# A change to a kernel

A Trainium2 kernel in raw Bass. Each change is traced through the code before it is run; then its result is given, and at the end why.

## The inputs

From the reference program:

~~~python
kernel_name = 'mk_perceiver_d2_seqx_r8_9d4441'
~~~

The reference program's inputs, by name, type and shape:

~~~text
x: float32 [128, 32, 128]
ctx_1024: float32 [128, 257, 128]
L0_xattn_Wk: float32 [128, 128]
L0_xattn_Wv: float32 [128, 128]
L0_xattn_bv: float32 [128]
L0_xattn_Wq: float32 [128, 128]
L0_xattn_bq: float32 [128]
L0_xattn_Wo: float32 [128, 128]
L0_xattn_bo: float32 [128]
L0_attn_Wq: float32 [128, 128]
L0_attn_bq: float32 [128]
L0_attn_Wk: float32 [128, 128]
L0_attn_bk: float32 [128]
L0_attn_Wv: float32 [128, 128]
L0_attn_bv: float32 [128]
L0_attn_Wpos: float32 [128, 128]
L0_attn_Wf: float32 [128, 128]
L0_attn_bf: float32 [128]
L0_attn_u: float32 [16, 8]
L0_attn_v: float32 [16, 8]
L0_attn_gamma: float32 [128]
L0_attn_beta: float32 [128]
L0_ffn_Wg: float32 [128, 8]
L0_ffn_alpha: float32 [8]
L0_ffn_ln_w: float32 [8, 128]
L0_ffn_ln_b: float32 [8, 128]
L0_ffn_fc1_w: float32 [8, 128, 512]
L0_ffn_fc1_b: float32 [8, 512]
L0_ffn_fc2_w: float32 [8, 512, 128]
L0_ffn_fc2_b: float32 [8, 128]
L1_xattn_Wq: float32 [128, 128]
L1_xattn_Wk: float32 [128, 128]
L1_xattn_Wv: float32 [128, 128]
L1_xattn_Wo: float32 [128, 128]
L1_xattn_bo: float32 [128]
L1_attn_w_q: float32 [128, 128]
L1_attn_w_k: float32 [128, 32]
L1_attn_w_v: float32 [128, 32]
L1_attn_w_o: float32 [128, 128]
L1_attn_norm_w: float32 [128]
L1_ffn_router_w: float32 [8, 128]
L1_ffn_w1: float32 [8, 128, 512]
L1_ffn_w2: float32 [8, 512, 128]
~~~

## The kernel

This version passes the check below. Parts that the changes do not touch are left out, as marked.

~~~python
from contextlib import ExitStack
import numpy as np
import concourse.bass as bass
from concourse import mybir
from concourse.alu_op_type import AluOpType as ALU
F32 = mybir.dt.float32
I32 = mybir.dt.int32
U32 = mybir.dt.uint32
ACT = mybir.ActivationFunctionType
AX = mybir.AxisListType
DS = bass.ds
P = 128
D = 128
SEQS, LEN = 128, 32
CTX = 257
B4 = P // LEN
TILES = SEQS // B4
HALF = TILES // 2
H, HD = 16, 8
G, H4 = 4, 4
KC = 86
CHUNKS = ((0, 86), (86, 86), (172, 85))
E, F, FC = 8, 512, 4
TOPK = 2
# ... lines 25 to 27 left out
WIDTH = D + 1
# ... lines 29 to 34 left out
C_ID, C_M16, C_M4G, C_M4P, C_R4 = 0, 128, 144, 148, 152
C_CAUSAL, C_ROPE, C_PE, C_IOTA = 184, 216, 248, 280
C_TRI, C_ONES = 288, 416
C_JOB, C_BASE = 544, 544 + JOBS
C_DEST, C_PAD = C_BASE + E, C_BASE + E + TOPK * TILES
# ... lines 40 to 46 stand in the diff
    c = np.zeros((P, C_ALL), np.float32)
    p = np.arange(P)
    c[:, C_ID:C_ID + P] = np.eye(P)
    c[p, C_M16 + p // HD] = 1.0
    c[p, C_M4G + (p // HD) % H4] = 1.0
# ... lines 52 to 54 left out
    c[:, C_CAUSAL:C_CAUSAL + LEN] = np.where(j <= i, 0.0, MASKED)
    d = np.arange(HD)
    theta = np.power(np.float32(10000.0), (-2.0 * (d // 2) / HD).astype(np.float32)).astype(np.float32)
    ang = np.arange(LEN, dtype=np.float32)[:, None] * theta[None, :]
# ... lines 59 to 64 stand in the diff
    pe[:, 0::2], pe[:, 1::2] = np.sin(pa), np.cos(pa)
    c[:, C_PE:C_PE + LEN] = pe.T
    c[:, C_IOTA:C_IOTA + E] = np.arange(E)
    c[:, C_TRI:C_TRI + P] = (p[:, None] < p[None, :])
# ... lines 69 to 71 left out
    c[:, C_DEST:C_DEST + TOPK * TILES] = TOPK * p[:, None] + [TOPK * P * t + k for t in range(TILES) for k in range(TOPK)]
    c[:, C_PAD:C_PAD + PADS] = TOPK * TOKENS + P * np.arange(PADS) + p[:, None]
    c[:, C_SECOND:C_SECOND + P] = (p % 32 == 1)[:, None]
    c[:, C_FIRST:C_FIRST + P] = p[:, None] == LEN * (p[None, :] // LEN)
# ... lines 76 to 81 left out
class Tile:
    def __init__(self, step, p, stage, halves=HALF, unroll=2):
        self.half, self.par, self.unroll = step + (p - stage) // unroll, (p - stage) % unroll, unroll
        self.two = self.par % 2
        self.known = isinstance(step, int)
        self.live = not self.known or 0 <= self.half < halves
# ... lines 88 to 90 left out
    def cols(self, width=P):
        return DS(self.n * width, width) if not self.known else slice(self.n * width, (self.n + 1) * width)
    def nth(self, each=1):
        return (self.n + 1) * each
    def nth_of_pair(self, each=1):
        return (self.half + 1) * each
    def past(self, back=1):
        return not self.known or self.n >= back
# ... lines 99 to 102 left out
    def before(self, back=1, each=1):
        return (self.n + 1 - back) * each
def over_tiles(eng, stages, work, halves=HALF, unroll=2):
    if unroll > 2:
        halves = halves * 2 // unroll
    lag = -(-stages // unroll)
    first = lag + 1
    for step in range(first):
        for p in range(unroll):
            work(lambda s, a=step, b=p: Tile(a, b, s, halves, unroll))
    with eng.Fori(first, halves) as step:
        for p in range(unroll):
            work(lambda s, a=step, b=p: Tile(a, b, s, halves, unroll))
    for step in range(halves, halves + lag):
        for p in range(unroll):
            work(lambda s, a=step, b=p: Tile(a, b, s, halves, unroll))
# ... lines 119 to 122 left out
        self.x_new = m.sem(name + "_x_new")
# ... lines 124 to 128 left out
    def dve(self, dve, t):
        m, nc = self.m, self.m.nc
        dve.wait_ge(self.x_new, t.nth())
        nc.vector.memset(m.gate[:, 0:1], 0.0)
        nc.vector.bn_stats(self.bnst[:, t.par, :], m.X[:, t.cols()]).then_inc(self.stats_done, 1)
        dve.wait_ge(self.stats_done, t.nth())
        if t.past(2):
            dve.wait_ge(self.pool_step, t.before(2, self.steps))
        nc.vector.memset(m.gate[:, 1:2], 0.0)
        nc.vector.bn_aggr(self.mv[:, t.par, :], self.bnst[:, t.par, :]).then_inc(self.mv_ready, 1)
# ... lines 139 to 180 left out
def normed(m, out, t, factor):
    return m.nc.vector.tensor_scalar(out, m.X[:, t.cols()], m.MEAN[:, t.cols(1)], factor[:, t.cols(1)],
                                     ALU.subtract, ALU.mult)
# ... lines 184 to 187 left out
def setup_pass(m):
# ... lines 189 to 192 left out
    evac = m.sem("fold_evacuated")
    zeroed = m.sem("setup_zeroed")
    last_done, last_stored = m.sem("setup_last_values"), m.sem("setup_last_stored")
    tail = Tail(m, "setup", [sinks(m, "z")])
# ... lines 197 to 200 left out
    with nc.Block() as block:
        @block.sync
        def _(sp):
# ... lines 204 to 206 left out
            for dst, src in loads:
                sp.dma_start(dst, src).then_inc(loaded, 16)
# ... lines 209 to 212 left out
        def _(pe):
            pe.wait_ge(loaded, 16 * len(loads))
            mm = nc.tensor.matmul
# ... lines 216 to 218 left out
            mm(m.ps[1][:, 0:D], ws["Wv0"][:, :], ws["Wo0T"][:, :], **one).then_inc(folded, 1)
            bias = [("bv0", "Wo0T", 0), ("bv_a", "Wf", 1), (None, None, 2)]
            for n, (vec, wt, row) in enumerate(bias):
                dst = m.ps[2 + n][:, 0:D]
# ... lines 223 to 225 left out
                mm(dst, ones_row, m.rows[0:1, row * D:(row + 1) * D], start=not vec, stop=True).then_inc(folded, 1)
            mm(m.ps[5][:, 0:LEN], ws["Wpos"][:, :], c[:, C_PE:C_PE + LEN], **one).then_inc(folded, 1)
            mm(m.ps[6][:, 0:D], ws["ctx_last"][:, :], ws["WvT_x"][:, :], **one).then_inc(folded, 1)
            mm(m.ps[7][:, 0:SEQS], ws["WkT_x"][:, :], ws["ctx_last"][:, :], **one).then_inc(folded, 1)
        @block.vector
        def _(dve):
            nc.vector.memset(m.ptab[:, :, :], 0.0).then_inc(zeroed, 1)
            tail.dve_all(dve, x_in)
            dve.wait_ge(folded, 7)
            nc.vector.tensor_copy(m.last_values[:, :], m.ps[6][:, 0:D]).then_inc(last_done, 1)
            nc.vector.tensor_copy(m.last_keys[:, :], m.ps[7][:, 0:SEQS]).then_inc(evac, 1)
            dve.wait_ge(zeroed, 1)
            s0 = float(D) ** -0.5
            nc.vector.tensor_scalar(m.M0[:, :], m.ps[0][:, 0:D], 1.0, None, ALU.mult).then_inc(evac, 1)
            nc.vector.tensor_scalar(m.c0[:, :], m.ps[0][:, D:D + 1], s0, None, ALU.mult).then_inc(evac, 1)
            nc.vector.tensor_copy(m.N0[:, :], m.ps[1][:, 0:D]).then_inc(evac, 1)
# ... lines 242 to 250 stand in the diff
        @block.gpsimd
        def _(pool):
            pool.wait_ge(loaded, 16 * len(loads))
            tail.pool_all(pool)
def cross_one_head(m):
# ... lines 256 to 258 left out
    s = {n: m.sem("p1_" + n) for n in (
        "zT_ps", "zT", "q_ps", "q", "scores", "maxed", "probs", "pT_ps", "pT", "o_ps", "o", "oT_ps", "oT", "y_ps",
        "recip", "xb", "z", "z2", "z2T_ps", "z2T", "q2_ps", "q2")}
    gamma, beta = m.colidx["gamma"], m.colidx["beta"]
    tail = Tail(m, "p1", [sinks(m, "ln")])
    ident = m.const[:, C_ID:C_ID + P]
    ps = m.ps
    s0 = float(D) ** -0.5
    with ExitStack() as own, nc.Block() as block:
        sb = lambda n, shape: own.enter_context(nc.sbuf_tensor("p1_" + n, shape, F32))
        ctxT = sb("ctxT", [P, 2, B4, CTX])
        ctxN = sb("ctxN", [KC, 2, B4, 3, D])
        z, o, zT, qT, oT = sb("z", [P, 2, D]), sb("o", [P, 2, D]), sb("zT", [P, 2, P]), sb("qT", [P, 2, P]), sb("oT", [P, 2, P])
        prob = sb("prob", [P, 2, CTX])
        pT = sb("pT", [KC, 2, 3, P])
        xb = sb("xb", [P, 2, D])
        z2, z2T = sb("z2", [P, 2, D]), sb("z2T", [P, 2, P])
        nmax, total, recip = sb("nmax", [P, 2]), sb("total", [P, 4]), sb("recip", [P, 2])
        STAGES = 9
        def bank_read(pe, a, b, read_a, read_b):
            if a.known and not a.live:
                pe.wait_ge(s[read_a], TILES)
# ... lines 281 to 286 left out
            def work(at):
                t = at(0)
                if t.live:
                    if t.past(2):
                        sp.wait_ge(s["scores"], t.before(2))
                    sp.dma_start(ctxT[:, t.par], m.ctxT_dram[:, t.cols(B4 * CTX)].rearrange(
                        "d (b k) -> d b k", k=CTX)).then_inc(ctx_in[t.par], 16)
            over_tiles(sp, 2, work)
        @block.tensor
        def _(pe):
            def work(at):
                t = at(2)
                if t.live:
# ... lines 300 to 303 left out
                    for b in range(B4):
                        last = nc.tensor.matmul(ps[3 + t.par][b * LEN:(b + 1) * LEN, 0:CTX],
# ... lines 306 to 321 left out
                    nc.tensor.matmul(ps[7][:, 0:D], oT[:, t.par, :], m.N0[:, :], start=True, stop=True).then_inc(s["y_ps"], 1)
# ... lines 323 to 327 left out
                    nc.tensor.matmul(ps[2][:, 0:P], m.M0[:, :], zT[:, t.par, :], start=True, stop=True).then_inc(s["q_ps"], 1)
# ... lines 329 to 337 left out
                    nc.tensor.transpose(ps[1][:, 0:P], o[:, t.par, :], ident).then_inc(s["oT_ps"], 1)
# ... lines 339 to 343 left out
                    nc.tensor.transpose(ps[0][:, 0:P], z[:, t.par, :], ident).then_inc(s["zT_ps"], 1)
# ... lines 345 to 435 left out
                    nc.vector.tensor_copy(pT[:KC, t.par, 0:2, :], ps[5][:KC, 0:2 * P]).then_inc(s["pT"], 1)
# ... lines 437 to 454 left out
        def _(pool):
            def work(at):
                t = at(4)
                if t.live:
                    if t.past(2):
                        pool.wait_ge(tail.x_new, t.before(2))
                    nc.gpsimd.tensor_tensor(xb[:, t.par, :], m.X[:, t.cols()], m.b0[:, :], ALU.add).then_inc(s["xb"], 1)
                t = at(6)
                if t.live:
                    tail.pool(pool, t)
                t = at(2)
                if t.live:
                    if t.past(2):
                        pool.wait_ge(s["o_ps"], t.before(2))
                    pool.dma_start(ctxN[:, t.par], m.ctxN_dram[DS(t.n, 1)].rearrange(
                        "a p (b c d) -> p (a b) c d", b=B4, c=3)).then_inc(rows_in[t.par], 16)
            over_tiles(pool, STAGES, work)
def relative_scores(m):
    nc, ps = m.nc, m.ps
    done, moved, stored = m.sem("p3_done"), m.sem("p3_moved"), [m.sem(f"p3_stored{n}") for n in range(4)]
    moved_a = m.sem("p3_moved_a")
    with ExitStack() as own, nc.Block() as block:
        rows = own.enter_context(nc.sbuf_tensor("p3_rows", [P, 4, H * LEN], F32))
        @block.tensor
        def _(pe):
            for i in range(LEN):
# ... lines 481 to 483 left out
                last = nc.tensor.matmul(bank[:, :, 0:i + 1], m.QV[:, i::LEN], m.ptab[:, :, LEN - i:LEN + 1],
                                        start=True, stop=(i == LEN - 1))
                if i < LEN - 1:
                    last = nc.tensor.matmul(bank[:, :, i + 1:LEN], m.QV[:, i + 1::LEN], m.ptab[:, :, 0:LEN - 1 - i],
                                            start=False, stop=True)
                last.then_inc(done, 1)
        @block.vector
        def _(dve):
            for i in range(0, LEN, 2):
                dve.wait_ge(done, i + 1)
                if i >= 4:
                    dve.wait_ge(stored[i % 4], 16 * (i // 4))
                nc.vector.tensor_copy(rows[:, i % 4, :], ps[i % 8][:, :]).then_inc(moved, 1)
        @block.scalar
        def _(act):
            for i in range(1, LEN, 2):
                act.wait_ge(done, i + 1)
                if i >= 4:
                    act.wait_ge(stored[i % 4], 16 * (i // 4))
                nc.scalar.activation(rows[:, i % 4, :], ps[i % 8][:, :], ACT.Copy).then_inc(moved_a, 1)
        @block.sync
# ... lines 505 to 518 stand in the diff
    ident = c[:, C_ID:C_ID + P]
# ... lines 520 to 537 stand in the diff
            wk, wv = m.w["Wk_a"][:, :], m.w["Wv_a"][:, :]
        else:
            wk, wv = m.w["w_k"][:, :], m.w["w_v"][:, :]
# ... lines 541 to 577 stand in the diff
                    pe.wait_ge(s["zT"], t.nth())
# ... lines 579 to 607 stand in the diff
                    pe.wait_ge(s["v"], t.nth(H4))
                    if t.past():
# ... lines 610 to 639 stand in the diff
        def _(act):
            def work(at):
                t = at(1)
                if t.live and relative:
# ... lines 644 to 686 stand in the diff
                    else:
                        nc.scalar.activation(zT4[:, t.par], four, ACT.Copy,
                                             scale=col("norm_w")).then_inc(s["zT"], 1)
                t = at(3)
# ... lines 691 to 699 stand in the diff
                        w = m.w1[:, e * F:(e + 1) * F]
                        nc.scalar.activation(w, w, ACT.Copy, scale=m.ln_w[:, e:e + 1]).then_inc(s["scaled"], 1)
# ... lines 702 to 744 stand in the diff
                    if t.past(2):
# ... lines 746 to 755 stand in the diff
                        dve.wait_ge(s["shifted"], t.before(2))
                    nc.vector.tensor_reduce(mx[:, t.par, :], by_head(score[:, t.par, :]), AX.X,
# ... lines 758 to 798 stand in the diff
                    sc = by_head(score[:, t.par, :])
                    nc.gpsimd.tensor_tensor(sc, sc, mx[:, t.par, :].unsqueeze(2).broadcast_to([P, H, LEN]),
                                            ALU.subtract).then_inc(s["shifted"], 1)
                t = at(6)
                if t.live:
                    tail.pool(pool, t)
                t = at(4)
                if t.live:
                    if t.past(2):
                        pool.wait_ge(tail.x_new, t.before(2))
                    if relative:
                        more = m.bA[:, :]
                    else:
                        pool.wait_ge(s["zres"], t.nth())
                        more = zres[:, t.par, :]
                    nc.gpsimd.tensor_tensor(xb[:, t.par, :], m.X[:, t.cols()], more, ALU.add).then_inc(s["xb"], 1)
# ... lines 815 to 819 left out
def cross_many_heads(m):
    nc, ps, c = m.nc, m.ps, m.const
    LAST = 2 * P
# ... lines 823 to 827 left out
    vl_in = [m.sem("p6_vl_in_a"), m.sem("p6_vl_in_b")]
    experts_in = m.sem("p6_experts_in")
    y_in = [m.sem("p6_y_in_a"), m.sem("p6_y_in_b")]
    tail = Tail(m, "p6", [sinks(m, "z"), sinks(m, "rms")])
    ident = c[:, C_ID:C_ID + P]
    ones, second, first = (c[:, k:k + P] for k in (C_ONES, C_SECOND, C_FIRST))
# ... lines 834 to 839 left out
    with ExitStack() as own, nc.Block() as block:
        sb = lambda n, shape: own.enter_context(nc.sbuf_tensor("p6_" + n, shape, F32))
        ctxT = sb("ctxT", [P, 2, B4, CTX])
        z, zT, oT, xb = (sb(n, [P, 2, P]) for n in ("z", "zT", "oT", "xb"))
        q_all = sb("q_all", [P, 2, B4, H4, LEN])
        kv, vl = sb("kv", [P, B4, 2 * (LAST + 1)]), sb("vl", [P, 2, B4, G, LEN])
        kT = kv[:, :, 0:CTX]
        v = kv[:, :, CTX:CTX + LAST].rearrange("p b (n e) -> p b n e", n=2)
        nm, nmT, p_last = sb("nm", [P, 2, P]), sb("nmT", [P, 2, P]), sb("p_last", [P, B4, P])
        pT, pS = sb("pT", [P, 2, G, 2 * P]), sb("pS", [P, 2, G, P])
        masked = sb("masked", [P, 2, H4, LEN])
        halves, recip = sb("halves", [P, 2, LEN]), sb("recip", [P, LEN])
# ... lines 852 to 858 left out
        def past(t, b, back):
            return t.past_unit(b, back, B4)
        @block.sync
        def _(sp):
            def work(at):
                t = at(0)
                if t.live:
                    if t.past(2):
                        sp.wait_ge(joined.x_new, t.before(2))
                    sp.dma_start(y[:, t.par, :], results[t.cols(), :]).then_inc(y_in[t.par], 16)
                t = at(2)
                if t.live:
                    if t.past(2):
                        sp.wait_ge(s["kv_ps"], t.before(2, B4))
                    sp.dma_start(ctxT[:, t.par], m.ctxT_dram[:, t.cols(B4 * CTX)].rearrange(
                        "d (b k) -> d b k", k=CTX)).then_inc(ctx_in[t.par], 16)
                    if t.past(2):
                        sp.wait_ge(s["sums_ps"], t.before(2, B4))
# ... lines 877 to 887 stand in the diff
            def scores_turned(t, b, following):
                pe.wait_ge(s["mT"], seq(t, b))
                if following.live:
                    pe.wait_ge(s["near_a"], seq(t, b, -1))
# ... lines 892 to 895 left out
                out = [turned_in(b)[g // 2][:, g % 2] for g in range(G)]
                for n in range(2):
                    for g in range(G):
                        rows = slice(32 * g, 32 * g + 32)
                        mm(out[g][:, n * P:(n + 1) * P], kT[rows, b, n * P:(n + 1) * P], q_all[rows, t.par, b],
                           start=True, stop=False, tile_position=(32 * g, 0))
                    for g in range(G):
                        two = slice(32 * g, 32 * g + 2)
                        last = mm(out[g][:, n * P:(n + 1) * P], second[two, :], nmT[two, b % 2, :],
                                  start=False, stop=True, tile_position=(32 * g, 0))
                last.then_inc(s["sT"], 1)
            def misc_read(b, nxt, prev):
                if b == 1 and nxt.live:
                    pe.wait_ge(s["zT"], nxt.nth())
                if b == 2 and nxt.live:
                    pe.wait_ge(s["q"], nxt.nth())
                if b == 3 and prev.live:
                    pe.wait_ge(tail.x_new, prev.nth())
            def weigh(t, b):
                pe.wait_ge(s["exp_b"], seq(t, b))
                pe.wait_ge(s["p_last"], seq(t, b))
                pe.wait_ge(vl_in[t.par], t.nth_of_pair(16 * G))
# ... lines 918 to 932 left out
                for g in range(G):
                    last = mm(out[g], ones[:, 0:32], pS[:, b % 2, g, :],
# ... lines 935 to 992 left out
                        nc.tensor.transpose(misc_ps, z[:, nxt.par, :], ident).then_inc(s["zT_ps"], 1)
# ... lines 994 to 1089 left out
                        nc.vector.tensor_scalar(zT[:, nxt.par, :], misc_ps, s0, None, ALU.mult).then_inc(s["zT"], 1)
# ... lines 1091 to 1147 left out
                        nc.gpsimd.tensor_tensor(xb[:, prev.par, :], m.X[:, prev.cols()], m.bX[:, :], ALU.add).then_inc(s["xb"], 1)
# ... lines 1149 to 1166 left out
def route(m, name, layer):
    nc, ps, c = m.nc, m.ps, m.const
# ... lines 1169 to 1171 left out
    SETS = 4
    scattered = [m.sem(name + f"_scattered{n}") for n in range(SETS)]
    ident = c[:, C_ID:C_ID + P]
    tri, ones = c[:, C_TRI:C_TRI + P], c[:, C_ONES:C_ONES + P]
# ... lines 1176 to 1180 left out
        sb = lambda n, shape, dt=F32: own.enter_context(nc.sbuf_tensor(name + "_" + n, shape, dt))
        z, zT, x = sb("z", [P, 2, P]), sb("zT", [P, 2, P]), sb("x", [P, SETS, TOPK, WIDTH])
        wg = sb("wg", [P, E])
        logits, best, which = sb("logits", [P, 2, E]), sb("best", [P, 2, E]), sb("which", [P, 2, E], U32)
# ... lines 1185 to 1194 left out
        full, before = sb("full", [P, E, TILES]), sb("before", [P, E, E])
# ... lines 1196 to 1221 left out
                    nc.tensor.transpose(ps[t.two][:, 0:P], z[:, t.two, :], ident).then_inc(s["zT_ps"], 1)
# ... lines 1223 to 1392 left out
            def work(at):
                t = at(6)
                if t.live:
                    pool.wait_ge(s["slot"], t.nth())
                    pool.wait_ge(s["x"], t.nth())
                    pool.wait_ge(s["dest"], t.nth())
                    if t.past():
                        pool.wait_ge(s["go"], t.before())
                    nc.gpsimd.tensor_tensor(tiny[:, :], c[:, 0:1], c[:, 0:1], ALU.mult).then_inc(s["go"], 1)
                    for k in range(TOPK):
                        nc.gpsimd.indirect_dma_start(
                            m.xs_dram[:, :], bass.IndirectOffsetOnAxis(ap=slot[:, t.par, k:k + 1], axis=0),
                            x[:, t.par, k, :], None).then_inc(scattered[t.par], 16)
# ... lines 1406 to 1408 left out
def experts(m, name, layer):
    nc, ps = m.nc, m.ps
    s = {n: m.sem(name + "_" + n) for n in ("xT_ps", "xT", "w", "h_ps", "h", "aT", "y_ps", "y", "dest", "go")}
    SETS = 8
# ... lines 1413 to 1417 left out
    ident = m.const[:, C_ID:C_ID + P]
    biased = layer == 0
    with ExitStack() as own, nc.Block() as block:
        sb = lambda n, shape: own.enter_context(nc.sbuf_tensor(name + "_" + n, shape, F32))
# ... lines 1422 to 1434 left out
            def work(at):
                t = at(0)
                if t.live:
                    if t.past(SETS):
                        sp.wait_ge(s["xT_ps"], t.before(SETS))
                        sp.wait_ge(s["dest"], t.before(SETS))
                    row = sp.value_load(m.job_row[0:1, t.cols(1)], min_val=0, max_val=SPARE + (E - 1) * P)
                    sp.dma_start(x[:, t.par, :], m.xs_dram[DS(row, P), :]).then_inc(x_in[t.par], 16)
# ... lines 1443 to 1445 left out
            def work(at):
                t = at(6)
                if t.live:
                    pool.wait_ge(s["y"], t.nth())
                    pool.wait_ge(s["dest"], t.nth())
                    if t.past():
                        pool.wait_ge(s["go"], t.before())
                    nc.gpsimd.tensor_tensor(tiny[:, :], m.const[:, 0:1], m.const[:, 0:1], ALU.mult).then_inc(s["go"], 1)
                    nc.gpsimd.indirect_dma_start(
                        m.ys_dram[:, :], bass.IndirectOffsetOnAxis(ap=dest[:, t.par:t.par + 1], axis=0),
                        y[:, t.par, :], None).then_inc(scattered[t.par], 16)
# ... lines 1457 to 1494 left out
            def work(at):
                t = at(3)
                if t.live:
                    act.wait_ge(s["h" if biased else "h_ps"], t.nth())
                    if t.past(2):
                        act.wait_ge(s["y_ps"], t.before(2))
                    nc.scalar.activation(aT[:, t.two, :], h[:, t.two, :] if biased else ps[2 + t.two][:, :],
                                         gelu).then_inc(s["aT"], 1)
                t = at(1)
                if t.live:
                    act.wait_ge(s["xT_ps"], t.nth())
                    if t.past(2):
                        act.wait_ge(s["h_ps"], t.before(2))
                    nc.scalar.activation(xT[:, t.two, :], ps[t.two][:, 0:P], ACT.Copy).then_inc(s["xT"], 1)
                    act.wait_ge(x_in[t.par], t.nth_of_pair(16))
                    if t.past(SETS):
                        act.wait_ge(scattered[t.par], t.half * 16)
                    nc.scalar.activation(dest[:, t.par:t.par + 1], x[:, t.par, D:D + 1], ACT.Copy).then_inc(s["dest"], 1)
# ... lines 1513 to 1552 left out
    x_new, stored = m.sem(name + "_x_new"), m.sem(name + "_stored")
# ... lines 1554 to 1593 left out
def build(nc, a, out, upto=99):
    m = Chip()
    m.nc = nc
    with ExitStack() as ctx:
# ... lines 1598 to 1606 left out
        sb = lambda name, shape, dt=F32: ctx.enter_context(nc.sbuf_tensor("sb_" + name, shape, dt))
        m.six = ctx.enter_context(nc.psum_tensor("six", [P, 6 * 512], F32))
        m.quad = m.six[:, 0:4 * 512]
        m.ps = [m.six[:, n * 512:(n + 1) * 512] for n in range(6)]
        m.ps += [ctx.enter_context(nc.psum_tensor(f"bank{n}", [P, 512], F32)) for n in range(6, 8)]
        m.X = sb("X", [P, TILES * D])
        m.MEAN, m.RZ, m.RN = sb("MEAN", [P, TILES]), sb("RZ", [P, TILES]), sb("RN", [P, TILES])
        m.const = sb("const", [P, C_ALL])
        m.bnst, m.mv, m.rstd = sb("bnst", [P, 2, 6]), sb("mv", [P, 2, 2]), sb("rstd", [P, 4])
        m.mv_all, m.factor = sb("mv_all", [P, 2 * TILES]), sb("factor", [P, TILES])
# ... lines 1617 to 1619 left out
        m.ptab = sb("ptab", [P, H, 1 + LEN])
        m.QV = sb("QV", [P, TILES * P])
        m.gates = sb("gates", [P, TILES, TOPK])
        m.b1, m.ln_w, m.ln_b = sb("b1", [P, E * FC]), sb("ln_w", [P, E]), sb("ln_b", [P, E])
        m.job_row, m.job_expert = sb("job_row", [P, JOBS], I32), sb("job_expert", [P, AROUND + JOBS + AROUND], I32)
        m.w1, m.w2 = sb("w1", [P, E * F]), sb("w2", [P, E * F])
        m.bias = sb("bias", [P, E * F])
        m.a = a
        m.bqu = sb("bqu", [P, 2])
        m.cols, m.rows = sb("cols", [P, len(COLS)]), sb("rows", [1, 3 * D])
        m.colidx = {n: k for k, n in enumerate(COLS)}
        m.c_bq0 = m.colidx["bq0"]
        m.w = {n: sb("w_" + n, [P, w]) for n, w in WEIGHTS.items()}
        m.setup_loads = [(m.const[:, :], a["const"]), (m.cols[:, :], a["cols"]), (m.rows[:, :], a["rows"])]
# ... lines 1634 to 1640 stand in the diff
        m.last_values = sb("last_values", [SEQS, D])
        m.last_keys = sb("last_keys", [P, SEQS])
        m.out_dram = out.rearrange("(t b) i d -> t (b i) d", b=B4)
        passes = [setup_pass, cross_one_head, relative_scores, relative_attention,
                  experts_one, cross_many_heads, causal_attention, experts_two]
# ... lines 1646 to 1648 left out
COLS = ("bq0", "bv0", "bv_a", "bq_a", "bk_a", "u", "v", "gamma", "beta", "norm_w")
# ... lines 1650 to 1687 left out
~~~

## The check

Each version is built for the chip and then run in the instruction-level simulator with its race detector on. The run must end, and the outputs must be finite and agree with the reference within bounds. A version can fail by a data race, a semaphore race, a deadlock, NaN or inf, wrong values, a read of memory that it has not written, or a refusal by the build. The simulator fills memory that was never written with NaN and refuses most reads of bytes that still belong to an earlier tile.

## Change 1, to the kernel above

~~~diff
--- before.py
+++ after.py
@@ -40,7 +40,8 @@
 C_POW = C_PAD + PADS
 C_Z, C_LN, C_RMS = C_POW + 1, C_POW + 3, C_POW + 5
 C_SECOND = C_POW + 7
-C_FIRST = C_SECOND + P
+C_QROPE = C_SECOND + P
+C_FIRST = C_QROPE + P
 C_FIRST_ROWS = C_FIRST + P
 C_ALL = C_FIRST_ROWS + 1
 def shape_constants():
@@ -59,6 +60,7 @@
     sign = np.where(np.arange(LEN) % 2 == 0, -1.0, 1.0)[:, None]
     rope = (np.cos(ang) + np.sin(ang) * sign).astype(np.float32)
     c[:, C_ROPE:C_ROPE + LEN] = rope.T[p % HD]
+    c[:, C_QROPE:C_QROPE + P] = (c[:, C_M4G:C_M4G + H4, None] * rope.T[p % HD][:, None, :]).reshape(P, P)
     inv = (1.0 / 10000.0 ** (np.arange(0.0, D, 2.0) / D)).astype(np.float32)
     pa = np.arange(LEN, dtype=np.float32)[:, None] * inv[None, :]
     pe = np.zeros((LEN, D), np.float32)
@@ -242,9 +244,10 @@
             for n, dst in enumerate((m.b0, m.bA, m.bX)):
                 nc.vector.tensor_copy(dst[:, :], m.ps[2 + n][:, 0:D]).then_inc(evac, 1)
             nc.vector.tensor_tensor(
-                m.ptab[:, :, 1:1 + LEN],
-                m.ps[5][:, 0:LEN].unsqueeze(1).broadcast_to([P, H, LEN]),
-                c[:, C_M16:C_M16 + H].unsqueeze(2).broadcast_to([P, H, LEN]), ALU.mult).then_inc(evac, 1)
+                m.ptab[:, :, 1:1 + LEN].rearrange("p (h g) j -> p h g j", g=G),
+                m.ps[5][:, 0:LEN].unsqueeze(1).unsqueeze(1).broadcast_to([P, H4, G, LEN]),
+                c[:, C_M16:C_M16 + H].rearrange("p (g h) -> p h g", g=G).unsqueeze(3).broadcast_to(
+                    [P, H4, G, LEN]), ALU.mult).then_inc(evac, 1)
             for k, (a, b) in enumerate(((m.colidx["bq_a"], m.colidx["u"]), (m.colidx["bq_a"], m.colidx["v"]))):
                 nc.vector.tensor_tensor(m.bqu[:, k:k + 1], m.cols[:, a:a + 1], m.cols[:, b:b + 1],
                                         ALU.add).then_inc(evac, 1)
@@ -505,14 +508,19 @@
         def _(sp):
             for i in range(LEN):
                 sp.wait_ge(moved_a if i % 2 else moved, i // 2 + 1)
-                sp.dma_start(m.bd_dram[:, i, :], rows[:, i % 4, :]).then_inc(stored[i % 4], 16)
+                sp.dma_start(m.bd_dram[:, :, i, :], rows[:, i % 4, :].rearrange(
+                    "p (h n) -> p h n", h=H4)).then_inc(stored[i % 4], 16)
             for n in range(4):
                 sp.wait_ge(stored[n], 16 * (LEN // 4))
+def load_expert(m, eng, layer, e, done):
+    part = slice(e * F, (e + 1) * F)
+    eng.dma_start(m.w1[:, part], m.a[f"w1_{layer}"][:, part]).then_inc(done, 16)
+    eng.dma_start(m.w2[:, part], m.a[f"w2_{layer}"][:, part]).then_inc(done, 16)
 def self_attention(m, name, relative):
     nc, ps, c = m.nc, m.ps, m.const
     s = {n: m.sem(name + "_" + n) for n in (
-        "z", "zT_ps", "zT", "qk_ps", "v_ps", "q", "k", "v", "k_dve", "k_pool", "scores", "summed", "maxed",
-        "shifted", "probs", "pT_ps", "pT", "o_ps", "recip", "o", "oT_ps", "oT", "y_ps", "xb", "zres", "ones",
+        "z", "zT_ps", "zT", "qk_ps", "v_ps", "q_sum", "q", "k", "v", "scores", "summed", "maxed",
+        "shifted", "probs", "pT", "o_ps", "recip", "o", "oT_ps", "oT", "y_ps", "xb", "zres", "ones",
         "experts_in", "b1_ps", "scaled")}
     bd_in = [m.sem(name + "_bd_in_a"), m.sem(name + "_bd_in_b")]
     tail = Tail(m, name, [sinks(m, "z")] + ([sinks(m, "ln")] if relative else []))
@@ -520,18 +528,20 @@
     col = lambda n: m.cols[:, m.colidx[n]:m.colidx[n] + 1]
     scale = float(D if relative else HD) ** -0.5
     STAGES = 5
-    BY_DVE = 3 if relative else 2
-    BY_POOL = B4 - BY_DVE
+    quad = m.quad[:, :].rearrange("p (g n) -> p g n", g=G)
+    zT_ps, oT_ps = ps[4][:, 0:P], ps[4][:, P:2 * P]
+    q_ps, k_ps, q2_ps = ps[5][:, 0:P], ps[5][:, P:2 * P], ps[5][:, 2 * P:3 * P]
+    v_ps, o_ps = ps[6], ps[7]
+    y_ps = quad[:, 0, P:2 * P]
     with ExitStack() as own, nc.Block() as block:
         sb = lambda n, shape: own.enter_context(nc.sbuf_tensor(name + "_" + n, shape, F32))
-        z, qT, kT = (sb(n, [P, 2, P]) for n in ("z", "qT", "kT"))
+        z, kT = (sb(n, [P, 2, P]) for n in ("z", "kT"))
+        q_all = sb("q_all", [P, 2, B4, H4, LEN])
         zT4 = sb("zT4", [P, 2, B4, H4, LEN])
-        k_all = sb("k_all", [P, 2, B4, H, LEN])
         v_all = sb("v_all", [P, 2, B4 * G, H4, HD + 1])
         bd = sb("bd", [P, 2, H * LEN])
-        score, prob = sb("score", [P, 2, H * LEN]), sb("prob", [P, 2, H * LEN])
+        score, prob, pT = (sb(n, [P, 2, H * LEN]) for n in ("score", "prob", "pT"))
         mx, recip = sb("mx", [P, 2, H]), sb("recip", [P, 2, H])
-        pT = sb("pT", [P, 2, G, P])
         o, oT, xb, zres = (sb(n, [P, 2, P]) for n in ("o", "oT", "xb", "zres"))
         wq = m.w["Wq_a" if relative else "w_q"][:, :]
         if relative:
@@ -541,37 +551,44 @@
         wo = m.w["Wf" if relative else "w_o"][:, :]
         rope = c[:, C_ROPE:C_ROPE + LEN].unsqueeze(1).broadcast_to([P, B4, LEN])
         by_seq = lambda ap: ap.rearrange("p (b i) -> p b i", i=LEN)
-        by_head = lambda ap: ap.rearrange("p (h j) -> p h j", j=LEN)
+        by_head = lambda ap: ap.rearrange("p (n j) -> p n j", j=LEN)
+        by_group = lambda ap: ap.rearrange("p (b g j) -> p g b j", b=B4, g=G)
         @block.sync
         def _(sp):
+            by_rows = m.bd_dram.rearrange("s h i n -> s (h i) n")
             def work(at):
                 t = at(2)
                 if t.live:
                     if t.past(2):
                         sp.wait_ge(s["summed"], t.before(2))
-                    sp.dma_start(bd[:, t.par, :], m.bd_dram.rearrange("s i n -> (s i) n")[t.cols(), :]
-                                 ).then_inc(bd_in[t.par], 16)
+                    sp.dma_start(bd[:, t.par, :].rearrange("p (b n) -> p b n", b=B4),
+                                 by_rows[t.cols(B4)].rearrange("b p n -> p b n")).then_inc(bd_in[t.par], 16)
+                    if t.known and 1 <= t.n <= E:
+                        load_expert(m, sp, 0, t.n - 1, s["experts_in"])
             if relative:
-                for dst, src in ((m.w1, "w1_0"), (m.w2, "w2_0"), (m.ln_w, "ln_wT"), (m.ln_b, "ln_bT"), (m.b1, "b1_T")):
+                over_tiles(sp, E + 2, work)
+                for dst, src in ((m.ln_w, "ln_wT"), (m.ln_b, "ln_bT"), (m.b1, "b1_T")):
                     sp.dma_start(dst[:, :], m.a[src]).then_inc(s["experts_in"], 16)
                 sp.dma_start(m.bias[:, :].rearrange("p (e f) -> p e f", e=E)[:, :, 0:D],
                              m.a["b2"].rearrange("p (e d) -> p e d", e=E)).then_inc(s["experts_in"], 16)
-                over_tiles(sp, 2, work)
-                sp.wait_ge(s["experts_in"], 16 * 6)
+                sp.wait_ge(s["experts_in"], 16 * (2 * E + 4))
         @block.tensor
         def _(pe):
+            mm = nc.tensor.matmul
             def work(at):
                 t = at(3)
                 if t.live:
                     pe.wait_ge(s["q"], t.nth())
-                    pe.wait_ge(s["k_dve"], t.nth(BY_DVE))
-                    pe.wait_ge(s["k_pool"], t.nth(BY_POOL))
-                    if t.past(2):
-                        pe.wait_ge(s["summed"], t.before(2))
+                    pe.wait_ge(s["k"], t.nth())
+                    if t.past():
+                        pe.wait_ge(s["summed"], t.before())
+                    if t.past(3):
+                        pe.wait_ge(tail.x_new, t.before(3))
                     for b in range(B4):
-                        last = nc.tensor.matmul(ps[3 + t.par][b * LEN:(b + 1) * LEN, :],
-                                                qT[:, t.par, b * LEN:(b + 1) * LEN], k_all[:, t.par, b],
-                                                start=True, stop=True, tile_position=(0, b * LEN))
+                        for g in range(G):
+                            rows, keys = slice(32 * g, 32 * g + 32), slice(b * LEN, (b + 1) * LEN)
+                            last = mm(quad[:, g, keys], q_all[rows, t.par, b], kT[rows, t.par, keys],
+                                      start=True, stop=True, tile_position=(32 * g, 0))
                     last.then_inc(s["scores"], 1)
                 t = at(1)
                 if t.live:
@@ -579,29 +596,33 @@
                     if t.past():
                         pe.wait_ge(s["q"], t.before())
                         pe.wait_ge(s["k"], t.before())
-                    nc.tensor.matmul(ps[1][:, 0:P], wq, zT4[:, t.par, :, 0, :], start=True, stop=True)
-                    nc.tensor.matmul(ps[1][:, P:2 * P], wk, zT4[:, t.par, :, 0, :], start=True, stop=True).then_inc(s["qk_ps"], 1)
-                t = at(4)
-                if t.live:
-                    pe.wait_ge(s["probs"], t.nth())
-                    if t.past():
-                        pe.wait_ge(s["pT"], t.before())
-                    for g in range(G):
-                        last = nc.tensor.transpose(ps[5][:, g * P:(g + 1) * P], prob[:, t.par, g * P:(g + 1) * P], ident)
-                    last.then_inc(s["pT_ps"], 1)
+                    mm(q_ps, wq, zT4[:, t.par, :, 0, :], start=True, stop=True)
+                    mm(k_ps, wk, zT4[:, t.par, :, 0, :], start=True, stop=True).then_inc(s["qk_ps"], 1)
+                t = at(5)
+                if t.live:
+                    pe.wait_ge(s["o"], t.nth())
+                    if at(1).live:
+                        pe.wait_ge(s["zT"], at(1).nth())
+                    nc.tensor.transpose(oT_ps, o[:, t.par, :], ident).then_inc(s["oT_ps"], 1)
                 t = at(2)
                 if t.live:
                     if t.past():
                         pe.wait_ge(s["v"], t.before(1, H4))
                     for b in range(B4):
-                        last = nc.tensor.matmul(ps[2][:, b * D:(b + 1) * D], zT4[:, t.par, b], wv, start=True, stop=True)
+                        last = mm(v_ps[:, b * D:(b + 1) * D], zT4[:, t.par, b], wv, start=True, stop=True)
                     last.then_inc(s["v_ps"], 1)
                 t = at(5)
                 if t.live:
-                    pe.wait_ge(s["o"], t.nth())
+                    pe.wait_ge(s["oT"], t.nth())
+                    if at(3).live:
+                        pe.wait_ge(s["summed"], at(3).nth())
+                    mm(y_ps, oT[:, t.par, :], wo, start=True, stop=True).then_inc(s["y_ps"], 1)
+                t = at(0)
+                if t.live:
+                    pe.wait_ge(s["z"], t.nth())
                     if t.past():
-                        pe.wait_ge(tail.x_new, t.before())
-                    nc.tensor.transpose(ps[7][:, P:2 * P], o[:, t.par, :], ident).then_inc(s["oT_ps"], 1)
+                        pe.wait_ge(s["zT"], t.before())
+                    nc.tensor.transpose(zT_ps, z[:, t.par, :], ident).then_inc(s["zT_ps"], 1)
                 t = at(4)
                 if t.live:
                     pe.wait_ge(s["pT"], t.nth())
@@ -610,30 +631,20 @@
                         pe.wait_ge(s["o"], t.before())
                     for b in range(B4):
                         for g in range(G):
-                            w = H4 * (HD + 1)
-                            last = nc.tensor.matmul(ps[6][b * LEN:(b + 1) * LEN, g * w:(g + 1) * w],
-                                                    pT[:, t.par, g, b * LEN:(b + 1) * LEN],
-                                                    v_all[:, t.par, b * G + g], start=True, stop=True,
-                                                    tile_position=(0, b * LEN))
+                            w, n = H4 * (HD + 1), b * G + g
+                            last = mm(o_ps[b * LEN:(b + 1) * LEN, g * w:(g + 1) * w],
+                                      pT[:, t.par, n * LEN:(n + 1) * LEN], v_all[:, t.par, n],
+                                      start=True, stop=True, tile_position=(0, b * LEN))
                     last.then_inc(s["o_ps"], 1)
-                t = at(5)
-                if t.live:
-                    pe.wait_ge(s["oT"], t.nth())
-                    nc.tensor.matmul(ps[7][:, 0:D], oT[:, t.par, :], wo, start=True, stop=True).then_inc(s["y_ps"], 1)
-                t = at(0)
-                if t.live:
-                    pe.wait_ge(s["z"], t.nth())
-                    if t.past():
-                        pe.wait_ge(s["zT"], t.before())
-                    nc.tensor.transpose(ps[0][:, 0:P], z[:, t.par, :], ident).then_inc(s["zT_ps"], 1)
-                t = at(0)
+                t = at(1)
                 if relative and t.known and t.n in range(TILES, TILES + E // 2):
-                    pe.wait_ge(s["experts_in"], 16 * 6)
-                    pe.wait_ge(s["zT"], TILES)
+                    pe.wait_ge(s["experts_in"], 16 * (2 * E + 4))
+                    pe.wait_ge(s["q"], TILES)
+                    pe.wait_ge(s["k"], TILES)
                     for e in range(2 * (t.n - TILES), 2 * (t.n - TILES) + 2):
                         for k in range(e * FC, (e + 1) * FC):
-                            last = nc.tensor.matmul(ps[0][:, k:k + 1], m.w1[:, k * P:(k + 1) * P], m.ln_b[:, e:e + 1],
-                                                    start=True, stop=True)
+                            last = mm(ps[5][:, k:k + 1], m.w1[:, k * P:(k + 1) * P], m.ln_b[:, e:e + 1],
+                                      start=True, stop=True)
                         last.then_inc(s["b1_ps"], 1)
             over_tiles(pe, STAGES, work)
         @block.scalar
@@ -644,43 +655,20 @@
                     act.wait_ge(s["qk_ps"], t.nth())
                     if t.past(2):
                         act.wait_ge(s["scores"], t.before(2))
-                    nc.scalar.activation(qT[:, t.par, :], ps[1][:, 0:P], ACT.Identity,
-                                         bias=m.bqu[:, 0:1]).then_inc(s["q"], 1)
-                    if t.past(2):
-                        act.wait_ge(s["k_dve"], t.before(2, BY_DVE))
-                        act.wait_ge(s["k_pool"], t.before(2, BY_POOL))
-                    nc.scalar.activation(kT[:, t.par, :], ps[1][:, P:2 * P], ACT.Identity,
-                                         bias=col("bk_a")).then_inc(s["k"], 1)
-                t = at(4)
-                if t.live:
-                    act.wait_ge(s["pT_ps"], t.nth())
-                    if t.past(2):
-                        act.wait_ge(s["o_ps"], t.before(2))
-                    nc.scalar.activation(pT[:, t.par], ps[5][:, :].rearrange("p (g n) -> p g n", g=G),
-                                         ACT.Copy).then_inc(s["pT"], 1)
+                    nc.scalar.activation(kT[:, t.par, :], k_ps, ACT.Identity, bias=col("bk_a")).then_inc(s["k"], 1)
+                    nc.scalar.activation(q2_ps, q_ps, ACT.Identity, bias=m.bqu[:, 0:1]).then_inc(s["q_sum"], 1)
                 t = at(5)
                 if t.live:
                     act.wait_ge(s["oT_ps"], t.nth())
                     if t.past(2):
                         act.wait_ge(s["y_ps"], t.before(2))
-                    nc.scalar.activation(oT[:, t.par, :], ps[7][:, P:2 * P], ACT.Copy).then_inc(s["oT"], 1)
-                t = at(2)
-                if t.live:
-                    act.wait_ge(s["v_ps"], t.nth())
-                    act.wait_ge(s["ones"], 3)
-                    if t.past(2):
-                        act.wait_ge(s["o_ps"], t.before(2))
-                    for h in range(H4):
-                        rows = slice(h * LEN, (h + 1) * LEN)
-                        nc.scalar.activation(v_all[rows, t.par, :, h, 0:HD],
-                                             ps[2][rows, :].rearrange("p (n h d) -> p n h d", h=H4, d=HD)[:, :, h, :],
-                                             ACT.Copy).then_inc(s["v"], 1)
+                    nc.scalar.activation(oT[:, t.par, :], oT_ps, ACT.Copy).then_inc(s["oT"], 1)
                 t = at(0)
                 if t.live:
                     act.wait_ge(s["zT_ps"], t.nth())
                     if t.past(2):
                         act.wait_ge(s["v_ps"], t.before(2))
-                    four = by_seq(ps[0][:, 0:P]).unsqueeze(2).broadcast_to([P, B4, H4, LEN])
+                    four = by_seq(zT_ps).unsqueeze(2).broadcast_to([P, B4, H4, LEN])
                     if relative:
                         nc.scalar.activation(zT4[:, t.par], four, ACT.Identity, scale=col("gamma"),
                                              bias=col("beta")).then_inc(s["zT"], 1)
@@ -691,9 +679,20 @@
                 if t.live:
                     act.wait_ge(s["shifted"], t.nth())
                     if t.past(2):
-                        act.wait_ge(s["pT_ps"], t.before(2))
+                        act.wait_ge(s["pT"], t.before(2))
                     nc.scalar.activation(prob[:, t.par, :], score[:, t.par, :], ACT.Exp, scale=scale).then_inc(s["probs"], 1)
-                t = at(1)
+                t = at(2)
+                if t.live:
+                    act.wait_ge(s["v_ps"], t.nth())
+                    act.wait_ge(s["ones"], 3)
+                    if t.past(2):
+                        act.wait_ge(s["o_ps"], t.before(2))
+                    for h in range(H4):
+                        rows = slice(h * LEN, (h + 1) * LEN)
+                        nc.scalar.activation(v_all[rows, t.par, :, h, 0:HD],
+                                             v_ps[rows, :].rearrange("p (n h d) -> p n h d", h=H4, d=HD)[:, :, h, :],
+                                             ACT.Copy).then_inc(s["v"], 1)
+                t = at(2)
                 if relative and t.known and t.n in range(TILES, TILES + E // 2):
                     for e in range(2 * (t.n - TILES), 2 * (t.n - TILES) + 2):
                         act.wait_ge(s["b1_ps"], e + 1)
@@ -702,43 +701,24 @@
             over_tiles(act, STAGES, work)
         @block.vector
         def _(dve):
-            def spread(t, b):
-                return nc.vector.tensor_tensor(
-                    k_all[:, t.par, b], kT[:, t.par, b * LEN:(b + 1) * LEN].unsqueeze(1).broadcast_to([P, H, LEN]),
-                    c[:, C_M16:C_M16 + H].unsqueeze(2).broadcast_to([P, H, LEN]), ALU.mult)
             nc.vector.memset(v_all[:, :, :, :, :], 0.0).then_inc(s["ones"], 1)
             dve.wait_ge(s["ones"], 1)
             for par in range(2):
                 nc.vector.tensor_copy(v_all[:, par, :, :, HD], c[:, C_M4P:C_M4P + H4].unsqueeze(1).broadcast_to(
                     [P, B4 * G, H4])).then_inc(s["ones"], 1)
-            def work(at):
-                t = at(2)
-                if t.live:
-                    dve.wait_ge(s["k"], t.nth())
-                    if t.past(2):
-                        dve.wait_ge(s["scores"], t.before(2))
-                    for b in range(BY_DVE):
-                        spread(t, b).then_inc(s["k_dve"], 1)
+            four_heads = [P, B4, H4, LEN]
+            if relative:
+                queries = q2_ps
+                factor = c[:, C_M4G:C_M4G + H4].unsqueeze(1).unsqueeze(3).broadcast_to(four_heads)
+            else:
+                queries = q_ps
+                factor = c[:, C_QROPE:C_QROPE + P].rearrange("p (h i) -> p h i", h=H4).unsqueeze(1).broadcast_to(four_heads)
+            def work(at):
                 t = at(0)
                 if t.live:
                     if t.past(2):
                         dve.wait_ge(s["zT_ps"], t.before(2))
                     normed(m, z[:, t.par, :], t, m.RN).then_inc(s["z"], 1)
-                t = at(4)
-                if t.live and not relative:
-                    if t.past(2):
-                        dve.wait_ge(s["xb"], t.before(2))
-                    normed(m, zres[:, t.par, :], t, m.RZ).then_inc(s["zres"], 1)
-                t = at(1)
-                if t.live and not relative:
-                    dve.wait_ge(s["qk_ps"], t.nth())
-                    if t.past(2):
-                        dve.wait_ge(s["scores"], t.before(2))
-                        dve.wait_ge(s["k_pool"], t.before(2, BY_POOL))
-                    nc.vector.tensor_tensor(by_seq(qT[:, t.par, :]), by_seq(ps[1][:, 0:P]), rope,
-                                            ALU.mult).then_inc(s["q"], 1)
-                    nc.vector.tensor_tensor(by_seq(kT[:, t.par, :]), by_seq(ps[1][:, P:2 * P]), rope,
-                                            ALU.mult).then_inc(s["k"], 1)
                 t = at(3)
                 if t.live:
                     dve.wait_ge(s["scores"], t.nth())
@@ -746,10 +726,11 @@
                         dve.wait_ge(s["probs"], t.before(2))
                     if relative:
                         dve.wait_ge(bd_in[t.par], t.nth_of_pair(16))
-                        more = by_head(bd[:, t.par, :])
+                        more = by_group(bd[:, t.par, :])
                     else:
-                        more = c[:, C_CAUSAL:C_CAUSAL + LEN].unsqueeze(1).broadcast_to([P, H, LEN])
-                    nc.vector.tensor_tensor(by_head(score[:, t.par, :]), by_head(ps[3 + t.par][:, :]), more,
+                        more = c[:, C_CAUSAL:C_CAUSAL + LEN].unsqueeze(1).unsqueeze(1).broadcast_to([P, G, B4, LEN])
+                    nc.vector.tensor_tensor(by_group(score[:, t.par, :]),
+                                            quad[:, :, 0:P].rearrange("p g (b j) -> p g b j", b=B4), more,
                                             ALU.add).then_inc(s["summed"], 1)
                     dve.wait_ge(s["summed"], t.nth())
                     if t.past(2):
@@ -758,41 +739,50 @@
                                             ALU.max).then_inc(s["maxed"], 1)
                 t = at(4)
                 if t.live:
+                    dve.wait_ge(s["probs"], t.nth())
+                    if t.past(2):
+                        dve.wait_ge(s["o_ps"], t.before(2))
+                    nc.vector.transpose(pT[:, t.par, :], prob[:, t.par, :]).then_inc(s["pT"], 1)
+                t = at(1)
+                if t.live:
+                    dve.wait_ge(s["q_sum" if relative else "qk_ps"], t.nth())
+                    if t.past(2):
+                        dve.wait_ge(s["scores"], t.before(2))
+                    nc.vector.tensor_tensor(q_all[:, t.par], by_seq(queries).unsqueeze(2).broadcast_to(four_heads),
+                                            factor, ALU.mult).then_inc(s["q"], 1)
+                    if not relative:
+                        nc.vector.tensor_tensor(by_seq(kT[:, t.par, :]), by_seq(k_ps), rope, ALU.mult).then_inc(s["k"], 1)
+                t = at(4)
+                if t.live and not relative:
+                    if t.past(2):
+                        dve.wait_ge(s["xb"], t.before(2))
+                    normed(m, zres[:, t.par, :], t, m.RZ).then_inc(s["zres"], 1)
+                t = at(5)
+                if t.live:
+                    dve.wait_ge(s["y_ps"], t.nth())
+                    dve.wait_ge(s["xb"], t.nth())
+                    nc.vector.tensor_tensor(m.X[:, t.cols()], y_ps, xb[:, t.par, :], ALU.add).then_inc(tail.x_new, 1)
+                    tail.dve(dve, t)
+                t = at(4)
+                if t.live:
                     dve.wait_ge(s["o_ps"], t.nth())
                     if t.past(2):
                         dve.wait_ge(s["oT_ps"], t.before(2))
-                    heads = ps[6][:, 0:H * (HD + 1)].rearrange("p (h n) -> p h n", n=HD + 1)
+                    heads = o_ps[:, 0:H * (HD + 1)].rearrange("p (h n) -> p h n", n=HD + 1)
                     nc.vector.reciprocal(recip[:, t.par, :], heads[:, :, HD]).then_inc(s["recip"], 1)
                     dve.wait_ge(s["recip"], t.nth())
                     nc.vector.tensor_tensor(o[:, t.par, :].rearrange("p (h d) -> p h d", d=HD), heads[:, :, 0:HD],
                                             recip[:, t.par, :].unsqueeze(2).broadcast_to([P, H, HD]),
                                             ALU.mult).then_inc(s["o"], 1)
-                t = at(5)
-                if t.live:
-                    dve.wait_ge(s["y_ps"], t.nth())
-                    dve.wait_ge(s["xb"], t.nth())
-                    nc.vector.tensor_tensor(m.X[:, t.cols()], ps[7][:, 0:D], xb[:, t.par, :],
-                                            ALU.add).then_inc(tail.x_new, 1)
-                    tail.dve(dve, t)
             over_tiles(dve, STAGES, work)
             if relative:
                 dve.wait_ge(s["b1_ps"], E)
                 nc.vector.tensor_tensor(m.bias[:, :].rearrange("p (e f) -> p e f", e=E)[:, :, D:D + FC],
-                                        ps[0][:, 0:E * FC].rearrange("p (e f) -> p e f", f=FC),
+                                        ps[5][:, 0:E * FC].rearrange("p (e f) -> p e f", f=FC),
                                         m.b1[:, :].rearrange("p (e f) -> p e f", f=FC), ALU.add).then_inc(s["scaled"], 1)
         @block.gpsimd
         def _(pool):
             def work(at):
-                t = at(2)
-                if t.live:
-                    pool.wait_ge(s["k"], t.nth())
-                    if t.past(2):
-                        pool.wait_ge(s["scores"], t.before(2))
-                    for b in range(BY_DVE, B4):
-                        nc.gpsimd.tensor_tensor(
-                            k_all[:, t.par, b],
-                            kT[:, t.par, b * LEN:(b + 1) * LEN].unsqueeze(1).broadcast_to([P, H, LEN]),
-                            c[:, C_M16:C_M16 + H].unsqueeze(2).broadcast_to([P, H, LEN]), ALU.mult).then_inc(s["k_pool"], 1)
                 t = at(3)
                 if t.live:
                     pool.wait_ge(s["maxed"], t.nth())
@@ -877,11 +867,11 @@
                     for g in range(G):
                         sp.dma_start(vl[32 * g:32 * g + 1, t.par, :, g, :], last_values[g:g + 1, DS(t.n, 1)].rearrange(
                             "g a b e -> g (a b) e")).then_inc(vl_in[t.par], 16)
-            sp.dma_start(m.w1[:, :], m.a["w1_1"]).then_inc(experts_in, 16)
-            sp.dma_start(m.w2[:, :], m.a["w2_1"]).then_inc(experts_in, 16)
+                    if t.known and 1 <= t.n <= E:
+                        load_expert(m, sp, 1, t.n - 1, experts_in)
             sp.wait_ge(s["zeroed"], 2)
-            over_tiles(sp, 2, work)
-            sp.wait_ge(experts_in, 32)
+            over_tiles(sp, E + 2, work)
+            sp.wait_ge(experts_in, 16 * 2 * E)
         @block.tensor
         def _(pe):
             mm = nc.tensor.matmul
@@ -1634,7 +1624,7 @@
         m.setup_loads += [(m.w[n][:, :], a[n]) for n in WEIGHTS]
         m.x_dram = a["x"].rearrange("(t b) i d -> t (b i) d", b=B4)
         m.ctxT_dram, m.ctxN_dram = a["ctxT"], a["ctxN"]
-        m.bd_dram = nc.dram_tensor("bd_scores", [SEQS, LEN, H * LEN], F32).ap()
+        m.bd_dram = nc.dram_tensor("bd_scores", [SEQS, H4, LEN, G * LEN], F32).ap()
         m.xs_dram = nc.dram_tensor("expert_inputs", [SPARE + E * P, WIDTH], F32).ap()
         m.ys_dram = nc.dram_tensor("expert_outputs", [TOPK * TOKENS + PADS * P, D], F32).ap()
         m.vl_dram = nc.dram_tensor("last_values", [SEQS, D], F32).ap()
~~~

### Trace

1. Hunks in order.
 - Constants: `C_QROPE` adds 128 columns before `C_FIRST`, filled from `C_M4G` and `rope`.
 - Setup: `ptab` head order becomes (h g).
 - `relative_scores`: stores into `bd_dram[:, :, i, :]`. `load_expert` is added.
 - `self_attention` semaphores: `k_dve`, `k_pool`, `pT_ps` leave; `q_sum` joins.
 - PSUM map: scores in banks 0-3, zT/oT bank 4, q/k/q2 bank 5, v bank 6, o bank 7, y in bank 0 columns 128-255.
 - Buffers: `k_all`, `qT` leave; `q_all` joins; `pT` becomes [P, 2, 512].
 - SP: new bd view, spread expert loads, count 2E+4.
 - PE, ACT and DVE are reordered, and Pool loses its `k_all` job; the b1 work moves to `ps[5]`.
 - `cross_many_heads`: spread loads, wait 16·2E. `bd_dram` is reshaped.

2. Constants. `c[:, C_M4G:C_M4G + H4, None]` is [128,4,1] and `rope.T[p % HD][:, None, :]` is [128,1,32]. The product reshapes to [128,128] as (h,i). It is non-zero only where (p//8)%4 equals h. `c[p, C_M4G + ...]` stands above it, so the mask is filled first. The offsets of `C_FIRST`, `C_FIRST_ROWS` and `C_ALL` follow.

3. Head order of the position scores. `ptab` slot 4h+g takes `C_M16` column 4g+h through `"p (g h) -> p h g"`. A bank in `relative_scores` therefore holds (h, g, j). The store splits 512 columns into [4,128], landing at [s, h, i, (g j)]. The read for tile t takes sequences 4t..4t+3 as [(h i), b, (g j)], so `bd` has partition (h,i) and free (b,g,j), which `by_group` expects. Sizes are 128x4x128 on both sides.

4. Scores. For b, g the stationary operand is `q_all[32g.., par, b]`, K=32, M=128 as (h,i). The moving operand is 32 keys of `kT` on the same partitions. Output is 128x32 at `quad[:, g, 32b..]`. The mask in `factor` keeps head 4g+h only, so each product is the wanted head. Could row tiles meet in one bank, which raises a collision by the Trainium skill's PSUM page? Row tile g always writes bank g, so no two row tiles share one.

5. DVE operands. `summed` reads one PSUM input [P,4,4,32] across four banks, with the other in SBUF, and writes `score` as (b,g,j). The q product has one PSUM input and three free dims, as do the `ptab` operands. The advanced details page of the Trainium skill allows one instruction over several PSUM banks. The causal table depends on the query in a 32-row block; its exact `i` definition is left out, but the former rows (b,i) and new rows (h,i) both need p%32.

6. Transpose. `nc.vector.transpose(pT, prob)` works on 32x32 blocks, per the VectorE page of the Trainium skill. Block (h; b,g) becomes rows (h,j), columns i. The o matmul takes columns 32n..32n+31 with n=4b+g and `v_all[:, par, n]`, whose rows (h,j) are non-zero at slot h. Output row is 32b+i, column 36g+9h+d. The denominator sits at HD through `C_M4P`. `heads` reads this order.

7. Loop reach. `STAGES`=5 gives lag 3, steps 0-3 known, Fori 4-15, tail 16-18. At step 18, p=0, stage 5 gives half 15, par 1: tile 31. All tiles finish. For PE at iteration k the order is score(k-3), qk(k-1), oT transpose(k-5), v(k-2), y(k-5), zT(k), o(k-4).

8. Bank 0, shared by scores and y. y(k-5) waits `summed` of tile k-3, so DVE has left the bank. Score(n) waits `summed` n and `x_new` n-2. At n=3 that is x_new>=1, covering y(0) from the previous iteration. In the tail scores stop: does y(30) overwrite y(29) unread? PE waited `oT` of 30, which follows `o`(30). DVE issues x_new(29) and `tail.dve`, with `dve.wait_ge(self.x_new, t.nth())`, before o(30). The chain closes it. At y(30) tile 32 is not live, but y(29) already waited summed 32.

9. Bank 4. The oT transpose waits `s["zT"]` for tile k-1, so ACT has read zT_ps. zT(k) comes after y(k-5), which waited `oT`(k-5), so ACT has read oT_ps. At k=33 `at(1)` is dead, but k=32 already waited zT>=32.

10. Bank 5, relative. ACT reads k_ps, then reads q_ps and writes q2_ps (fp32), then DVE reads after `q_sum`. ACT is strict FIFO, so the k read is over. PE overwrites only after q and k of the previous tile. Non-relative: DVE reads both and PE waits both. Banks 6 and 7 wait `v`·4 and `o` of the previous tile.

11. SBUF reuse. `q_all` and `kT` wait scores(n-2); `prob` waits `pT`(n-2); `pT` and `v_all` wait o_ps(n-2); `score` waits probs(n-2); `oT` waits y_ps(n-2). Removed `k_dve`/`k_pool` waits guarded only the removed `k_all` and its reads of kT.

12. Deadlock question. DVE order: z(k), summed(k-3), pT(k-4), q(k-1), zres, x_new(k-5), o(k-4). pT needs the previous iteration's exp. In the relative pass q needs ACT's first job, from qk(k-1). x_new needs y(k-5), whose oT needs ACT's `oT` job and whose v wait is met by ACT in k-1. PE's o(k-4) needs pT, issued by DVE before its y_ps wait. ACT's zT needs PE zT(k), after y, whose needs are met above. Exp needs `shifted`, from Pool after `maxed`. No cycle appears.

13. Expert loads. `over_tiles(sp, 10, work)`: lag 5, steps 0-5 known, stage 2 reaches n=9, so n=1..8 each load once. Tail tiles start at 30 and do not repeat them. Counts: 16+4=20, wait 320; second layer 16, wait 256. Only full totals are awaited. PE's b1 at stage 1 covers n=32..35 by step 18, p=0; ACT at stage 2 covers 35 at step 18, p=1. PE waits q and k at 32 before writing `ps[5]`. The last small loads follow bd(31), which needs summed>=30, already reachable at k=33.

14. Space. `k_all` frees 16 KiB per partition; `q_all` adds 4 KiB less 1 KiB for `qT`, `pT` is unchanged and const adds 512 B, so use in `self_attention` falls.

15. Weighing. No printed line leaves a fault. The riskiest new access is y in bank 0 beside the scores, closed by the `summed` and `x_new` waits and, in the tail, by DVE's order of x_new before o. Residual doubt is over builder limits on the four-dimensional patterns. The forecast is a pass.

Verdict before the run: it passes the check (chance of passing: 85 in 100).

### Result

The version passed the check. It also gave the right result on a Trainium2 chip.

## Why change 1 passed

A near version failed with a data race:

~~~text
RaceCondition: Single-core race (core 0)
WRITE(p6_vl) without proper synchronization with prior op WRITE(p6_vl) which is DVE instruction #1561, but this WRITE is only synchronized with DVE instructions through #1559. The current op is SDMA packets on HWDGE queue of SP (qSPDynamicHW) engines 0,1,2,3 (#233 on engine 0).
Prior Instruction I-10985 : DVE Memset out=[dt.float32@p6_vl_set:[[1024, 128], [1, 1024]]] mode=Const constant=0  update:S[p6_zeroed]++1
[cut]
~~~

From that version to this one:

~~~diff
--- before.py
+++ after.py
@@ -870,4 +870,5 @@
                     if t.known and 1 <= t.n <= E:
                         load_expert(m, sp, 1, t.n - 1, experts_in)
+            sp.wait_ge(s["zeroed"], 2)
             over_tiles(sp, E + 2, work)
             sp.wait_ge(experts_in, 16 * 2 * E)
~~~

The hunk in `cross_many_heads` rewrites the SP queue around `vl`. The two whole-table expert loads go, `load_expert` calls enter `work`, and the call becomes `over_tiles(sp, E + 2, work)`. The easiest thing to lose there is the line between them, `sp.wait_ge(s["zeroed"], 2)`.

The near version lacks exactly that line. Its message names both writes. One is a DVE Memset on `p6_vl_set`, instruction #1561, which carries `update:S[p6_zeroed]++1`. The other is an SDMA write from the SP queue into `p6_vl`, ordered with DVE only through #1559. That DMA is the load of `vl[32 * g:32 * g + 1, t.par, :, g, :]`. On the first two tiles `t.past(2)` is false, so no reuse wait stands before it. A memset landing late could zero the fresh last values. Here the DMA queue waits for both `zeroed` increments before the first tile. The rule comes from the message and the Bass code: writes to the same bytes by a DMA queue and an engine, with no drain or barrier between them, need a semaphore wait.

In `self_attention`, the `summed`, `x_new`, `oT` and `zT` waits order the new sharing of banks 0 and 4. The heads stay consistent from `ptab` through `bd`, `score` and `pT` to `v_all`. This version passed the simulator and gave the right result on the chip; the near version on a chip is not run.

The trace in hindsight. Steps 4 and 8 to 10 carried the forecast: row tile g keeps to bank g, score(3) waits x_new >= 1, and y(30) follows x_new(29) through DVE's order. Recounted, the loop reach (tile 31 at step 18, p=0), the waits of 320 and 256, and the loads for n=1..8 hold.

Step 13 covered the `cross_many_heads` hunk by load counts alone. It did not name `sp.wait_ge(s["zeroed"], 2)`, the line whose loss the near version shows, so its safety there went unargued. Step 3 took the layout of `bank` from left-out lines, and step 5 said that the causal table's `i` is left out. The pass settles both, and the doubt in step 15 over the four-dimensional patterns.

To carry over. When loads are moved into a tile loop on a DMA queue, check that the wait for the buffers' memsets still stands before the first trip, since reuse waits under `t.past(2)` do not cover the first two tiles.
